# A change to a kernel

A Trainium2 kernel in raw Bass. Each change is traced through the code before it is run; then its result is given, and at the end why.

## The inputs

From the reference program:

~~~python
kernel_name = 'mk_hybrid_d1_jaxref_r8_098fc5'
~~~

The reference program's inputs, by name, type and shape:

~~~text
L0_attn_a_x: float32 [2, 1024, 128]
L0_attn_a_w_in: float32 [384, 128]
L0_attn_a_kernel_offsets: float32 [16, 16]
L0_attn_a_kernel_amplitudes: float32 [16, 16]
L0_attn_a_kernel_sharpness: float32 [16, 16]
L0_attn_b_W_in: float32 [128, 772]
L0_attn_b_conv_w: float32 [4, 512]
L0_attn_b_conv_b: float32 [512]
L0_attn_b_dt_bias: float32 [4]
L0_attn_b_A_log: float32 [4]
L0_attn_b_D: float32 [4]
L0_attn_b_norm_w: float32 [256]
L0_attn_b_W_out: float32 [256, 128]
L0_ffn_router_w: float32 [64, 128]
L0_ffn_correction_bias: float32 [64]
L0_ffn_up_w: float32 [64, 128, 64]
L0_ffn_down_w: float32 [64, 64, 128]
L0_ffn_shared_up_w: float32 [128, 256]
L0_ffn_shared_down_w: float32 [256, 128]
~~~

## The kernel

This version passes the check below. Parts that the changes do not touch are left out, as marked.

~~~python
import math
import struct
from contextlib import ExitStack
import concourse.bass as bass
from concourse import mybir
ALU = mybir.AluOpType
ACT = mybir.ActivationFunctionType
AX_X = mybir.AxisListType.X
F32 = mybir.dt.float32
BF16 = mybir.dt.bfloat16
F16 = mybir.dt.float16
F32R = mybir.dt.float32r
P = 128
D = 128
T = 2048
NT = T // P
BANK = 512
NQ = T // BANK
QT = BANK // P
LN_EPS = 1e-5
class Chain:
    def __init__(self, eng, sem, base=0):
        self.eng, self.sem, self.base, self.n = eng, sem, base, 0
    def add(self, ins):
        ins.then_inc(self.sem, 1)
        self.n += 1
        return ins
    def sync(self):
        self.eng.wait_ge(self.sem, self.base + self.n)
    def link(self, ins):
        self.add(ins)
        self.sync()
class Machine:
    def __init__(self, nc, ctx):
        self.nc, self.ctx = nc, ctx
        self.sems = []
    def sb(self, name, shape, dt=F32, ctx=None):
        return (ctx or self.ctx).enter_context(self.nc.sbuf_tensor(name, shape, dt))
    def ps(self, name, shape, dt=F32, ctx=None):
        return (ctx or self.ctx).enter_context(self.nc.psum_tensor(name, shape, dt))
    def sem(self, name):
        s = self.nc.alloc_semaphore(name=name)
        self.sems.append(s)
        return s
# ... lines 45 to 56 left out
    m.after = m.sb("after", [P, P])
# ... lines 58 to 64 left out
def constants_first(m, pool):
    m.nc.gpsimd.memset(m.ident[:], 0.0).then_inc(m.filled, 1)
    pool.wait_ge(m.filled, 1)
    pool_select(m, m.ident[:], [[-1, P]], 0, ALU.not_equal, 1.0, 1).then_inc(m.ident_made, 1)
TURN_MADE = 7
def constants_turn(m, pool):
    nc = m.nc
    for t in (m.identb, m.flip_sum, m.pick):
        nc.gpsimd.memset(t[:], 0.0).then_inc(m.turn_made, 1)
    pool.wait_ge(m.turn_made, 3)
    pool_select(m, m.pick[:], [[-32, 4], [-1, 9]], 0, ALU.not_equal, 1.0, 1).then_inc(m.turn_made, 1)
    pool_select(m, m.identb[:], [[-1, P]], 0, ALU.not_equal, 1.0, 1).then_inc(m.turn_made, 1)
    pool_select(m, m.flip_sum[:], [[1, 64]], -63, ALU.not_equal, 1.0, 1).then_inc(m.turn_made, 1)
    pool.wait_ge(m.turn_made, 6)
    pool_select(m, m.flip_sum[:], [[1, 64]], -127, ALU.not_equal, 1.0, 1).then_inc(m.turn_made, 1)
def constants_rest(m, pool):
    nc = m.nc
    for t in (m.upto, m.after, m.ones):
        nc.gpsimd.memset(t[:], 1.0).then_inc(m.filled, 1)
    pool.wait_ge(m.filled, 4)
# ... lines 85 to 94 stand in the diff
        ch.link(eng.tensor_tensor(fix, fix, x, ALU.mult))
        ch.link(eng.tensor_scalar(fix, fix, -0.5, 1.5, ALU.mult, ALU.add))
        ch.link(eng.tensor_tensor(root, root, fix, ALU.mult))
class LayerNorm:
    def __init__(self, m, tag, xn, xnT, bank):
        self.m, self.xn, self.xnT, self.bank = m, xn, xnT, bank
        self.tmp = m.sb(f"{tag}_tmp", [P, 8, NT], ctx=m.stage)
        self.stat = m.sem(f"{tag}_ln_order")
        self.var = m.sem(f"{tag}_var_ready")
        self.std = m.sem(f"{tag}_std_ready")
        self.norm = m.sem(f"{tag}_xn_ready")
        self.turned = m.sem(f"{tag}_turned")
        self.ready = m.sem(f"{tag}_xnT_ready")
    def vector(self, v, loaded=None):
        m, nc = self.m, self.m.nc
        ch = Chain(v, self.stat)
        if loaded:
            for t in range(NT):
                if t % QT == 0:
                    v.wait_ge(loaded[t // QT], 16)
# ... lines 115 to 118 left out
        mean, dif, sq, m2, var, rstd = (self.tmp[:, i, :] for i in (0, 1, 2, 3, 4, 6))
        tt, ts = nc.vector.tensor_tensor, nc.vector.tensor_scalar
        ch.add(tt(mean, me, mo, ALU.add))
        ch.add(tt(dif, me, mo, ALU.subtract))
        ch.link(tt(m2, qe, qo, ALU.add))
        ch.link(tt(sq, dif, dif, ALU.mult))
        ch.add(ts(mean, mean, 0.5, None, ALU.mult))
        ch.link(nc.vector.scalar_tensor_tensor(out=var, in0=sq, scalar=D / 4.0, in1=m2,
                                               op0=ALU.mult, op1=ALU.add))
        ts(var, var, 1.0 / D, LN_EPS, ALU.mult, ALU.add).then_inc(self.var, 1)
        v.wait_ge(self.std, 1)
        ch.link(nc.vector.reciprocal(rstd, self.tmp[:, 5, :]))
        for t in range(NT):
            ts(self.xn[:, t, :], m.x[:, t, :], mean[:, t:t + 1], rstd[:, t:t + 1],
               ALU.subtract, ALU.mult).then_inc(self.norm, 1)
    def scalar_root(self, a):
        a.wait_ge(self.var, 1)
        self.m.nc.scalar.activation(self.tmp[:, 5, :], self.tmp[:, 4, :], ACT.Sqrt).then_inc(self.std, 1)
    def scalar_quarter(self, a, q):
        a.wait_ge(self.turned, q + 1)
        self.m.nc.scalar.copy(self.xnT[:, q * BANK:(q + 1) * BANK], self.bank(q)).then_inc(self.ready, 1)
    def tensor_quarter(self, pe, q):
        pe.wait_ge(self.norm, QT * (q + 1))
        if q >= 2:
            pe.wait_ge(self.ready, q - 1)
        for k in range(QT):
            last = self.m.nc.tensor.transpose(self.bank(q)[:, k * P:(k + 1) * P],
                                              self.xn[:, QT * q + k, :], self.m.ident[:])
        last.then_inc(self.turned, 1)
E_ALL = 64
PAIRS = E_ALL // 2
HID = 64
GROUPS = 8
GE = E_ALL // GROUPS
# ... lines 153 to 157 left out
HALVES = 2
TH = T // HALVES
HT = NT // HALVES
QH = NQ // HALVES
FFN_UNITS = NPAIRS * QH
# ... lines 163 to 168 left out
LAG = 5
def allot_weights(m):
    m.wu_h, m.wu_l = (m.sb(f"wu_{k}", [D, NPAIRS, P], F32R) for k in ("high", "low"))
    m.wd_h, m.wd_l = (m.sb(f"wd_{k}", [P, NPAIRS, D], F32R) for k in ("high", "low"))
def run(program):
    for _ in program:
        pass
def weave(main, side):
    side = iter(side)
    due = next(side, None)
    for k, _ in enumerate(main):
        while due is not None and due <= k + 1:
            due = next(side, None)
# ... lines 182 to 194 stand in the diff
        self.xn, self.xnT = xn, xnT
        self.score, self.sfc, self.masked, self.struck = quarters
        self.rc = self.struck.rearrange("p (k a) e -> p k a e", a=QH)
        self.rcT = rcT if rcT is not None else self.score.rearrange("p t e -> p (t e)")
        self.guess, self.fix = (xn[:, k * HT // 2:(k + 1) * HT // 2, :].rearrange("p t (a e) -> p (t a) e", e=E_ALL)
                                for k in range(2))
# ... lines 201 to 208 stand in the diff
        self.rank = sb("rank", [P, HT, GROUPS])
        self.wsum = sb("wsum", [P, 2, HT])
class Router:
    def __init__(self, m, sb, tag):
        self.rw, self.rwT, self.cbias = sb("rw", [E_ALL, D]), sb("rwT", [D, E_ALL]), sb("cbias", [P, E_ALL])
        self.rw_in, self.cbias_in = m.sem(f"{tag}_rw_in"), m.sem(f"{tag}_cbias_in")
        self.turned, self.ready = m.sem(f"{tag}_rw_turned"), m.sem(f"{tag}_rw_ready")
    def load(self, eng, router_w, correction_bias):
        eng.dma_start(self.rw[:], router_w).then_inc(self.rw_in, 16)
        eng.dma_start(self.cbias[:], correction_bias.rearrange("(a e) -> a e", a=1).broadcast_to([P, E_ALL])
                      ).then_inc(self.cbias_in, 16)
class FfnHead:
    def __init__(self, m, tag, b, tiles, router, xh, xl, c_rows, banks, plan, entry=None, spare=False):
        self.m, self.b, self.t, self.router, self.plan, self.spare = m, b, tiles, router, plan, spare
        self.xh, self.xl, self.c_rows, self.entry = xh, xl, c_rows, entry or {}
        self.turn_bank, self.logit_bank, self.c_bank = banks
        self.norm = RowNorm(m, f"{tag}{b}", tiles.xn, b * HT, HT, first=b * HT)
        self.before = None
        def sem(name):
            return m.sem(f"{tag}{b}_{name}")
        self.turned, self.xnT_ready = sem("turned"), sem("xnT_ready")
# ... lines 230 to 235 stand in the diff
        if key in self.entry:
            eng.wait_ge(*self.entry[key])
    def sync_program(self, sp):
        b = self.b
        sp.wait_ge(self.rcT_ready, 1)
        sp.dma_start(self.c_rows[QH * b:QH * (b + 1)].rearrange("q e t -> (q e) t"), self.t.rcT).then_inc(self.rc_out, 16)
        if not self.spare:
            sp.wait_ge(self.rc_out, 16)
    def tensor_program(self, pe):
        m, nc, t, at, router = self.m, self.m.nc, self.t, self.plan, self.router
        for j in range(QH):
            yield at.turn[j]
            pe.wait_ge(self.norm.norm, QT * (j + 1))
            self.enter(pe, "turn")
            for k in range(QT):
# ... lines 251 to 264 stand in the diff
        last.then_inc(self.logits_ready, 1)
        yield at.store
        pe.wait_ge(self.rc_ready, QH if self.spare else 1)
        for k in range(QT):
            last = nc.tensor.transpose(self.c_bank[:, k * P:(k + 1) * P], t.rc[:, k, :, :].rearrange("p a e -> p (a e)"),
                                       m.ident[:])
        last.then_inc(self.rcT_done, 1)
    def scalar_program(self, a):
        nc, t, at = self.m.nc, self.t, self.plan
        yield at.var
        if not self.spare:
            self.norm.scalar_root(a)
        yield at.score
        if self.before:
            a.wait_ge(self.before.rc_out, 16)
        self.enter(a, "score")
        a.wait_ge(self.logits_ready, 1)
        score = t.score.rearrange("p t e -> p (t e)")
# ... lines 283 to 289 stand in the diff
            nc.scalar.activation(t.guess, score, ACT.Sqrt).then_inc(self.root_ready, 1)
# ... lines 291 to 297 stand in the diff
        nc, t, at = self.m.nc, self.t, self.plan
        yield at.var
        self.norm.pool_scale(pool)
        for j in range(QH):
            yield at.turn[j]
            cols = slice(j * BANK, (j + 1) * BANK)
            pool.wait_ge(self.xnT_ready, j + 1)
            nc.gpsimd.tensor_copy(self.xh[:, cols], t.xnT[:, cols]).then_inc(self.x_high, 1)
            pool.wait_ge(self.x_high, j + 1)
            nc.gpsimd.tensor_tensor(self.xl[:, cols], t.xnT[:, cols], self.xh[:, cols].bitcast(F32),
                                    ALU.subtract).then_inc(self.x_low, 1)
    def token_gains(self, v, ch):
        nc, t = self.m.nc, self.t
        total, gain, fix = t.wsum[:, 0, :], t.wsum[:, 1, :], t.top[:, :, 0]
        ch.link(nc.vector.tensor_scalar(total, total, 1.0 / ROUTE_SCALE, None, ALU.mult))
        ch.link(root_guess(self.m, ch, gain, total))
        refine_root(nc.vector, ch, gain, total, fix)
        ch.link(nc.vector.tensor_scalar(gain, gain, -0.5, None, ALU.mult))
        nc.vector.tensor_tensor(t.sfc, t.struck, gain.unsqueeze(2).broadcast_to([P, HT, E_ALL]),
                                ALU.mult).then_inc(self.c_ready, 1)
    def spare_shares(self, v, ch):
        nc, t = self.m.nc, self.t
        v.wait_ge(self.c_ready, 1)
        v.wait_ge(self.root_ready, 1)
        ch.add(nc.vector.tensor_tensor(t.sfc, t.sfc, t.guess, ALU.mult))
        v.wait_ge(self.root_ready, 2)
        ch.link(nc.vector.tensor_tensor(t.fix, t.fix, t.root, ALU.mult))
        for q in range(QH):
            cols = slice(QT * q, QT * (q + 1))
            nc.vector.scalar_tensor_tensor(out=t.rc[:, :, q, :], in0=t.fix[:, cols, :], scalar=-3.0, in1=t.sfc[:, cols, :],
                                           op0=ALU.add, op1=ALU.mult).then_inc(self.rc_ready, 1)
    def vector_program(self, v):
        nc, t, at, router = self.m.nc, self.t, self.plan, self.router
        tt, ts = nc.vector.tensor_tensor, nc.vector.tensor_scalar
        yield at.var
        self.enter(v, "var")
        self.norm.vector_variance(v, 0)
        if self.spare:
            self.norm.vector_guess(v)
        yield at.rows[0]
        self.enter(v, "rows")
        if self.spare:
# ... lines 340 to 366 stand in the diff
            nonlocal place
            place += at.every
            return place
        yield place
        ch = Chain(v, self.route)
        if self.before is None:
            v.wait_ge(router.cbias_in, 16)
        v.wait_ge(self.score_ready, 1)
        if self.spare:
# ... lines 376 to 406 stand in the diff
        ch.sync()
# ... lines 408 to 429 stand in the diff
        ch.link(ts(wsum[:, 0, :], wsum[:, 0, :], 1e-20, None, ALU.add))
        yield more()
        if self.spare:
            self.token_gains(v, ch)
            yield at.root
            self.spare_shares(v, ch)
            yield at.store
            v.wait_ge(self.rcT_done, 1)
            nc.vector.tensor_copy(t.rcT, self.c_bank).then_inc(self.rcT_ready, 1)
# ... lines 439 to 461 stand in the diff
    def __init__(self, m, tag):
        def sem(name):
            return m.sem(f"{tag}_{name}")
        self.c_in = [sem(f"c_in{k}") for k in range(C_SLOTS)]
        self.up_done, self.gate_done, self.square_done = sem("up_done"), sem("gate_done"), sem("square_done")
        self.high_done, self.low_done, self.down_done = sem("high_done"), sem("low_done"), sem("down_done")
        self.outT_ready, self.out_turned, self.x_ready = sem("outT"), sem("out_turned"), sem("x_ready")
        self.stats_taken, self.stored = sem("stats_taken"), sem("stored")
def share_rows(m, tag):
    return m.nc.dram_tensor(f"{tag}_c_rows", [NQ, E_ALL, BANK], F32).ap()
def moe_ffn(m, tag, router_w, correction_bias, c_rows, first_done=False, out=None):
    nc = m.nc
    with ExitStack() as stage:
        m.stage = stage
        def sb(name, shape, dt=F32):
            return m.sb(f"{tag}_{name}", shape, dt, stage)
        acc = m.ps(f"{tag}_acc", [P, QH, BANK], ctx=stage)
# ... lines 479 to 482 left out
        xh, xl = zip(x0, x1)
        cw = sb("cw", [P, C_SLOTS, QH, BANK])
# ... lines 485 to 487 left out
        outT = sb("outT", [P, QH, BANK])
        router = Router(m, sb, tag)
        four = sb("routing", [P, 4, HT, E_ALL])
        tiles = HeadTiles(sb, sb("xn", [P, HT, D])[:], sb("xnT", [D, TH])[:], [four[:, k, :, :] for k in range(4)])
        banks = ((misc[:, 0, :], misc[:, 1, :]), misc[:, 0, :], misc[:, 1, :])
        heads = [None if first_done and b == 0 else
                 FfnHead(m, tag, b, tiles, router, xh[b][:], xl[b][:], c_rows, banks, AMONG_UNITS) for b in range(HALVES)]
        heads[1].before = heads[0]
        u = FfnUnits(m, tag)
        class Unit:
            def __init__(self, n):
                self.n, self.b, i = n, n // FFN_UNITS, n % FFN_UNITS
                self.pp, self.j = i // QH, i % QH
                self.q = QH * self.b + self.j
                self.share = self.b * PAIRS + self.pp - SHARED if self.pp >= SHARED else None
# ... lines 503 to 516 left out
        def sp_store(sp):
            for q in range(NQ):
                yield PAIRS + 4 if q < QH else 2 * PAIRS
                sp.wait_ge(u.x_ready, q + 1)
                sp.dma_start(out[q], m.x[:, QT * q:QT * (q + 1), :]).then_inc(u.stored, 16)
            sp.wait_ge(u.stored, 16 * NQ)
        def pe_units(pe):
            def up(unit):
                n, cols = unit.n, slice(unit.j * BANK, (unit.j + 1) * BANK)
                if n % FFN_UNITS == 0 and heads[unit.b]:
                    pe.wait_ge(heads[unit.b].x_low, QH)
# ... lines 528 to 559 left out
        def act_units(a):
            def high(n):
# ... lines 562 to 564 left out
                nc.scalar.copy(act_h[:, n % PART_SLOTS, :], act[:, n % ACT_SLOTS, :]).then_inc(u.high_done, 1)
            for n in range(ALL_UNITS):
# ... lines 567 to 569 left out
                nc.scalar.activation(act[:, n % ACT_SLOTS, :], gated[:, n % GATE_SLOTS, :], ACT.Square).then_inc(u.square_done, 1)
# ... lines 571 to 574 left out
        def act_tail(a):
            for q in range(NQ):
                yield tail_place(q)
                b, j = q // QH, q % QH
                a.wait_ge(u.down_done, FFN_UNITS * (b + 1) - QH + j + 1)
                if b:
                    a.wait_ge(u.out_turned, j + 1)
                nc.scalar.copy(outT[:, j, :], acc[:, j, :]).then_inc(u.outT_ready, 1)
        def pool_units(pool):
            for n in range(ALL_UNITS):
                pool.wait_ge(u.high_done, n + 1)
                nc.gpsimd.tensor_tensor(act_l[:, n % PART_SLOTS, :], act[:, n % ACT_SLOTS, :],
                                        act_h[:, n % PART_SLOTS, :].bitcast(F32), ALU.subtract).then_inc(u.low_done, 1)
# ... lines 588 to 603 left out
        def dve_tail(v):
            for q in range(NQ):
                yield tail_place(q) + 4
                v.wait_ge(u.out_turned, q + 1)
                rows = m.x[:, QT * q:QT * (q + 1), :].rearrange("p t d -> p (t d)")
                nc.vector.tensor_tensor(rows, misc[:, q % QH, :], rows, ALU.add).then_inc(u.x_ready, 1)
# ... lines 610 to 647 left out
HD = D // HEADS
KERNELS = 16
BATCH = 2
L = T // BATCH
LT = L // P
G4 = 4
HEAD_GROUPS = HEADS // G4
# ... lines 655 to 658 left out
HALF = P // 2
# ... lines 660 to 681 left out
class Pair:
    def __init__(self, n):
        self.n, self.phase, p = n, n // PHASE_PAIRS, n % PHASE_PAIRS
        self.it, self.lh = self.phase // 2, self.phase % 2
        self.b, self.g = self.it % BATCH, self.it // BATCH
        self.hp, self.lbq, self.mh = p // 8, p % 8 // 2, p % 2
        self.lb = self.lh * (LT // 2) + self.lbq
        self.last = p == PHASE_PAIRS - 1
# ... lines 690 to 698 left out
class Slots:
    def __init__(self):
        self.start, self.end, self.n = {}, {}, 0
        for n in range(AHEAD):
            self.take(("pair", n), 2)
            if n + 1 == TURN_FIRST_AFTER:
                self.take(("maxima", 0), 1)
        for S in range(ALL_STEPS):
            pairs = pairs_of_step(S)
            for n in pairs[:1]:
                self.take(("pair", n), 2)
            if phase_out_in(S) is not None:
                self.take(("out", phase_out_in(S)), 1)
            if phase_turned_in(S) is not None:
                self.take(("maxima", phase_turned_in(S)), 1)
            for n in pairs[1:]:
                self.take(("pair", n), 2)
        self.take(("out", PHASES - 1), 1)
        self.pairs_over = self.start["maxima", PHASES - 1]
        self.out_bank = self.pairs_over % SLOTS
        self.others = [k for k in range(SLOTS) if k != self.out_bank]
# ... lines 720 to 724 left out
        at = self.start["out", phase]
        return (self.out_bank, at) if at >= self.pairs_over else (at % SLOTS, at + 1 - SLOTS)
class RowNorm:
    def __init__(self, m, tag, xn, t0, n, first=0):
        self.m, self.xn, self.tiles, self.first = m, xn, range(t0, t0 + n), first
        self.cut = slice(t0, t0 + n)
        self.tmp = m.sb(f"{tag}_tmp", [P, 7, n], ctx=m.stage)
        self.stat = m.sem(f"{tag}_ln_order")
        self.var = m.sem(f"{tag}_var_ready")
        self.std = m.sem(f"{tag}_std_ready")
        self.scale = m.sem(f"{tag}_scale_order")
        self.norm = m.sem(f"{tag}_xn_ready")
# ... lines 737 to 740 left out
    def vector_variance(self, v, base):
        m, nc = self.m, self.m.nc
        ch = Chain(v, self.stat, base)
# ... lines 744 to 746 left out
        mean, dif, sq, m2, var = (self.tmp[:, i, :] for i in range(5))
        tt, ts = nc.vector.tensor_tensor, nc.vector.tensor_scalar
# ... lines 749 to 753 left out
        ch.link(nc.vector.scalar_tensor_tensor(out=var, in0=sq, scalar=D / 4.0, in1=m2,
                                               op0=ALU.mult, op1=ALU.add))
        ts(var, var, 1.0 / D, LN_EPS, ALU.mult, ALU.add).then_inc(self.var, 1)
        self.ch = ch
    def scalar_root(self, a):
        a.wait_ge(self.var, 1)
        self.m.nc.scalar.activation(self.tmp[:, 5, :], self.tmp[:, 4, :], ACT.Sqrt).then_inc(self.std, 1)
# ... lines 761 to 763 left out
    def vector_guess(self, v):
        v.wait_ge(self.var, 1)
        root_guess(self.m, self.ch, self.tmp[:, 6, :], self.tmp[:, 4, :]).then_inc(self.std, 1)
# ... lines 767 to 771 left out
    def vector_rows(self, v, t0, n):
        m, nc = self.m, self.m.nc
        mean, rstd = self.tmp[:, 0, :], self.tmp[:, 6, :]
        for t in range(t0, t0 + n):
            k = t - self.tiles[0]
            nc.vector.tensor_scalar(self.xn[:, t - self.first, :], m.x[:, t, :], mean[:, k:k + 1], rstd[:, k:k + 1],
                                    ALU.subtract, ALU.mult).then_inc(self.norm, 1)
def attention(m, x, w_in, offsets, amplitudes, sharpness, up_w, down_w, shared_up_w, shared_down_w,
              router_w, correction_bias, c_rows, early):
    nc = m.nc
    with ExitStack() as stage:
        before = ExitStack()
# ... lines 784 to 786 left out
        def sb(name, shape, dt=F32):
            return m.sb(f"at_{name}", shape, dt, stage)
        def sem(name):
            return m.sem(f"at_{name}")
        kd = nc.dram_tensor("k_parts", [HEADS, QK_ROWS, T], BF16).ap()
        qd = nc.dram_tensor("q_parts", [HEADS, QK_ROWS, T], BF16).ap()
# ... lines 793 to 797 left out
        xn, xnT = pre("xn", [P, NT, D]), pre("xnT", [D, T])
# ... lines 799 to 832 left out
        turned, xnT_ready = sem("turned"), sem("xnT_ready")
# ... lines 834 to 859 left out
        router = Router(m, sb, "at")
# ... lines 861 to 866 left out
        head = FfnHead(m, "f1", 0, tiles, router, m.x0[0][:], m.x0[1][:], c_rows, (free, free[1], free[0]),
                       AMONG_STEPS, entry, spare=True)
# ... lines 869 to 885 left out
        def store_piece(eng, b, kind, piece, cut, out):
            at = [r for r, term in enumerate(TERMS) if term[1 - kind] == piece]
            step = at[1] - at[0] if len(at) > 1 else 1
            rows = (kd, qd)[kind][:, :, b * L:(b + 1) * L].rearrange("h (d r) l -> (h d) r l", d=HD)
            src = parts[cut, b, kind, piece, :].unsqueeze(1).broadcast_to([cut.stop - cut.start, len(at), L])
            eng.dma_start(rows[cut, at[0]:at[-1] + 1:step, :], src).then_inc(out, 16)
# ... lines 892 to 938 left out
        with nc.Block() as block:
            @block.sync
            def _(sp):
                rows = x.rearrange("b (q t p) d -> (b q) p t d", p=P, t=QT)
                for q in range(NQ):
                    sp.dma_start(m.x[:, QT * q:QT * (q + 1), :], rows[q]).then_inc(x_in[q], 16)
                pieces = list(enumerate((high_ready, mid_ready, low_ready)))
                sp.wait_ge(high_first, 2)
                for piece, ready in pieces:
                    sp.wait_ge(ready, 4 if piece else 2)
# ... lines 949 to 976 left out
                for piece, ready in pieces:
                    sp.wait_ge(ready, 8 if piece else 6)
# ... lines 979 to 986 left out
                for S in range(ALL_STEPS):
                    it, s = S // STEPS, S % STEPS
                    b, g = it % BATCH, it // BATCH
                    more = g + 1 < HEAD_GROUPS
# ... lines 991 to 1017 left out
            def pool_program(pool):
# ... lines 1019 to 1030 left out
                def low_part(n):
                    pool.wait_ge(mid_ready, n + 1)
                    tt(part(n, 2), rest[:, n % 4, :], part(n, 1), ALU.subtract).then_inc(low_ready, 1)
# ... lines 1034 to 1038 left out
                for n in range(KINDS // 2, KINDS):
                    pool.wait_ge(high_ready, n - 1)
                    tt(whole[:, n % 4, :], whole[:, n % 4, :], part(n, 0), ALU.subtract).then_inc(rest_ready, 1)
# ... lines 1042 to 1044 left out
                    tt(part(n, 2), whole[:, n % 4, :], part(n, 1), ALU.subtract).then_inc(low_ready, 1)
# ... lines 1046 to 1056 left out
                def cut_maxima(phase):
                    def piece(k):
                        return negm[:, :, k, :]
                    def top(k):
# ... lines 1061 to 1068 left out
                    nc.gpsimd.tensor_copy(piece(0), top(0)).then_inc(m_order, 1)
                    done()
                    tt(top(1), top(0), piece(0), ALU.subtract).then_inc(m_order, 1)
                    done()
                    nc.gpsimd.tensor_copy(piece(1), top(1)).then_inc(m_order, 1)
                    done()
                    tt(piece(2), top(1), piece(1), ALU.subtract).then_inc(negm_ready, 1)
                cuts = 0
                def add_rows(phase):
                    it, lh = phase // 2, phase % 2
                    c0, t0 = it // BATCH * G4 * HD, it % BATCH * LT + lh * QT
                    rows = m.x[:, t0:t0 + QT, c0:c0 + G4 * HD]
                    pool.wait_ge(slots_free, slots.end["out", phase])
                    tt(rows, rows, onorm[:].rearrange("p t h e -> p t (h e)"), ALU.add).then_inc(x_added, 1)
                cut_maxima(0)
                def split_weights(k):
# ... lines 1085 to 1090 left out
                    for a, (high, low) in enumerate(((m.wu_h, m.wu_l), (m.wd_h, m.wd_l))):
# ... lines 1092 to 1094 left out
                        tt(low[:, cut, :], src, high[:, cut, :].bitcast(F32), ALU.subtract).then_inc(raw_low, 1)
# ... lines 1096 to 1106 left out
            def tensor_program(pe):
# ... lines 1108 to 1113 left out
                def turn_rows(q):
                    pe.wait_ge(norms[q // 2].norm, QT * (q % 2 + 1))
# ... lines 1116 to 1118 left out
                def project(n):
                    pe.wait_ge(xnT_ready, n // 2 + 1)
# ... lines 1121 to 1173 left out
                def turn_outputs(phase):
                    bank, freed = slots.out(phase)
# ... lines 1176 to 1192 left out
                def biases(S, hp):
                    for piece in range(2):
                        for j in range(2):
                            half = slice(HALF * j, HALF * (j + 1))
# ... lines 1197 to 1212 left out
                pe.wait_ge(xnT_ready, NQ)
                pe.wait_ge(b_lo_ready, 1)
                more = second_batch()
# ... lines 1216 to 1263 left out
            def scalar_program(a):
# ... lines 1265 to 1269 left out
                def square(g):
                    act(gau[:, g, :], ramp[:], ACT.Square, bias=off[:, g:g + 1]).then_inc(square_ready, 1)
# ... lines 1272 to 1274 left out
                def high_part(n):
                    a.wait_ge(proj_done, n + 1)
                    nc.scalar.copy(part(n, 0), proj_bank(n)).then_inc(high_ready, 1)
# ... lines 1278 to 1281 left out
                nc.scalar.copy(wT[:, 0:2, :].rearrange("p a d -> p (a d)"), pv[:, 0:2 * D]).then_inc(w_ready, 1)
# ... lines 1283 to 1288 left out
                nc.scalar.copy(b_hi[:], s1[:, 2, :]).then_inc(b_hi_ready, 1)
# ... lines 1290 to 1296 left out
                for n in range(KINDS // 2, KINDS):
                    a.wait_ge(proj_done, n + 1)
                    nc.scalar.copy(whole[:, n % 4, :], proj_bank(n)).then_inc(whole_ready, 1)
                    nc.scalar.copy(part(n, 0), proj_bank(n)).then_inc(high_ready, 1)
                for g in range(NQ):
                    a.wait_ge(v_done, g + 1)
                    nc.scalar.copy(v_nat[:, g * QT:(g + 1) * QT, :].rearrange("p t d -> p (t d)"), v_bank(g)).then_inc(v_copied, 1)
# ... lines 1304 to 1306 left out
                def take_outputs(phase):
# ... lines 1308 to 1310 left out
                    nc.scalar.copy(oT[:], pv[:]).then_inc(oT_ready, 1)
# ... lines 1312 to 1321 left out
            def vector_program(v):
                tt, ts, stt = nc.vector.tensor_tensor, nc.vector.tensor_scalar, nc.vector.scalar_tensor_tensor
# ... lines 1324 to 1329 left out
                ts(off[:], off[:], -1.0, None, ALU.mult).then_inc(signs, 1)
# ... lines 1331 to 1333 left out
                def rows_turned(q):
                    v.wait_ge(turned, q + 1)
                    nc.vector.tensor_copy(xnT[:, q * BANK:(q + 1) * BANK], s1[:, q % 2, :]).then_inc(xnT_ready, 1)
# ... lines 1337 to 1339 left out
                tt(amp_of[:], amp_mask[:], amp[:].unsqueeze(2).broadcast_to([P, HG, 2 * HEADS]), ALU.mult).then_inc(amp_ready, 1)
                for n in range(KINDS // 2):
# ... lines 1342 to 1347 left out
                    tt(rest[:, n, :], proj_bank(n), part(n, 0), ALU.subtract).then_inc(proj_read, 1)
# ... lines 1349 to 1354 left out
                tt(b_lo[:], s1[:, 2, :], b_hi[:], ALU.subtract).then_inc(b_lo_ready, 1)
# ... lines 1356 to 1383 left out
                def add_outputs(phase):
# ... lines 1385 to 1390 left out
                    nc.vector.reciprocal(rden[:], t4[:, :, :, HD]).then_inc(o_order, 1)
# ... lines 1392 to 1397 left out
                    rows = m.x[:, t0:t0 + QT, c0:c0 + G4 * HD]
                    tt(rows, rows, onorm[:].rearrange("p t h e -> p t (h e)"), ALU.add).then_inc(x_added, 1)
# ... lines 1400 to 1438 left out
CONV = 4
CB = (INNER + 2 * STATE) // P
# ... lines 1441 to 1445 left out
def mamba(m, W_in, conv_w, conv_b, dt_bias, A_log, Dskip, norm_w, W_out):
    nc = m.nc
    with ExitStack() as stage:
        m.stage = stage
        def sb(name, shape, dt=F32):
            return m.sb(f"ss_{name}", shape, dt, stage)
        def sem(name):
            return m.sem(f"ss_{name}")
        ZD = INNER + SH
        xn, xnT = sb("xn", [P, NT, D]), sb("xnT", [D, T])
        wzd, wx = sb("wzd", [D, ZD]), sb("wx", [D, CB, P])
        NV = CONV * CB + CB + 2
        rows, cols = sb("rows", [NV, P]), sb("cols", [P, NV])
        tap = cols[:, 0:CONV * CB].rearrange("p (k b) -> p k b", k=CONV)
        cbias, normw = cols[:, CONV * CB:CONV * CB + CB], cols[:, CONV * CB + CB:NV]
# ... lines 1461 to 1502 left out
        ssq_ready, ms_ready, root_ready, rms_ready = sem("ssq_ready"), sem("ms_ready"), sem("root_ready"), sem("rms_ready")
# ... lines 1504 to 1509 left out
        with nc.Block() as block:
            @block.sync
            def _(sp):
                sp.dma_start(rows[0:CONV * CB, :], conv_w.rearrange("k (b c) -> (k b) c", c=P)).then_inc(v_loaded, 16)
                sp.dma_start(rows[CONV * CB:CONV * CB + CB, :], conv_b.rearrange("(b c) -> b c", c=P)).then_inc(v_loaded, 16)
                sp.dma_start(rows[CONV * CB + CB:NV, :], norm_w.rearrange("(b c) -> b c", c=P)).then_inc(v_loaded, 16)
                for t, src in ((dtb, dt_bias), (alog, A_log), (dsk, Dskip)):
                    sp.dma_start(t[:], src.rearrange("(a h) -> a h", a=1).broadcast_to([P, SH])).then_inc(v_loaded, 16)
# ... lines 1518 to 1524 left out
            def _(pe):
# ... lines 1526 to 1529 left out
                nc.tensor.transpose(ps[:, 7, 0:NV], rows[:], m.ident[0:NV, 0:NV]).then_inc(cols_turned, 1)
# ... lines 1531 to 1533 left out
                for n in range(NU):
                    q, blk = n // CB, n % CB
                    if blk == 0:
                        pe.wait_ge(ln.ready, q + 1)
# ... lines 1538 to 1604 left out
            def _(a):
# ... lines 1606 to 1610 left out
                nc.scalar.copy(cols[:], ps[:, 7, 0:NV]).then_inc(cols_ready, 1)
# ... lines 1612 to 1615 left out
                for n in range(NU):
# ... lines 1617 to 1619 left out
                    act(xc[:, blk, s, c0:c0 + BANK], ps[:, 2 + n % 2, :], ACT.Identity,
                        bias=cbias[:, blk:blk + 1], scale=tap[:, CONV - 1, blk:blk + 1]).then_inc(raw_ready, 1)
# ... lines 1622 to 1680 left out
            def _(pool):
# ... lines 1682 to 1691 left out
                ts = nc.gpsimd.tensor_scalar
# ... lines 1693 to 1750 left out
            def _(v):
                tt, ts, stt = nc.vector.tensor_tensor, nc.vector.tensor_scalar, nc.vector.scalar_tensor_tensor
# ... lines 1753 to 1834 left out
def hybrid_block(nc, x, w_in, offsets, amplitudes, sharpness, W_in, conv_w, conv_b, dt_bias, A_log, D_skip,
                 norm_w, W_out, router_w, correction_bias, up_w, down_w, shared_up_w, shared_down_w, out):
    with ExitStack() as ctx:
# ... lines 1838 to 1843 left out
        rows = [share_rows(m, tag) for tag in ("f1", "f2")]
# ... lines 1845 to 1878 left out
~~~

## The check

Each version is built for the chip and then run in the instruction-level simulator with its race detector on. The run must end, and the outputs must be finite and agree with the reference within bounds. A version can fail by a data race, a semaphore race, a deadlock, NaN or inf, wrong values, a read of memory that it has not written, or a refusal by the build. The simulator fills memory that was never written with NaN and refuses most reads of bytes that still belong to an earlier tile.

## Change 1, to the kernel above

~~~diff
--- before.py
+++ after.py
@@ -85,10 +85,16 @@
     pool_select(m, m.upto[:], [[1, P]], 0, ALU.is_ge, 0.0, -1).then_inc(m.made, 1)
     pool_select(m, m.after[:], [[-1, P]], -1, ALU.is_ge, 0.0, 1).then_inc(m.made, 1)
 ROOT_STEPS = 3
+RSQRT_BITS, HALF_RSQRT_BITS = 0x5F3759DF, 0x5EB759DF
+def root_shift(m, half, x):
+    bits = mybir.dt.int32
+    return m.nc.vector.tensor_scalar(half.bitcast(bits), x.bitcast(bits), 1, None, ALU.logical_shift_right)
+def root_magic(m, guess, half, magic=RSQRT_BITS):
+    bits = mybir.dt.int32
+    return m.nc.vector.tensor_scalar(guess.bitcast(bits), half.bitcast(bits), -1.0, float(magic), ALU.mult, ALU.add)
 def root_guess(m, ch, guess, x):
-    ts, bits = m.nc.vector.tensor_scalar, mybir.dt.int32
-    ch.link(ts(guess.bitcast(bits), x.bitcast(bits), 1, None, ALU.logical_shift_right))
-    return ts(guess.bitcast(bits), guess.bitcast(bits), -1.0, float(0x5F3759DF), ALU.mult, ALU.add)
+    ch.link(root_shift(m, guess, x))
+    return root_magic(m, guess, guess)
 def refine_root(eng, ch, root, x, fix):
     for _ in range(ROOT_STEPS):
         ch.link(eng.tensor_tensor(fix, root, root, ALU.mult))
@@ -182,13 +188,13 @@
     while due is not None:
         due = next(side, None)
 class HeadPlan:
-    def __init__(self, var, rows, turn, logits, score, route, every, store, root=None, newton=None):
-        self.var, self.rows, self.turn, self.logits = var, rows, turn, logits
+    def __init__(self, var, rows, turn, split, router, logits, score, route, every, store, root=None, newton=None):
+        self.var, self.rows, self.turn, self.split, self.router, self.logits = var, rows, turn, split, router, logits
         self.score, self.route, self.every, self.root, self.newton = score, route, every, root, newton
         self.store = store
-AMONG_UNITS = HeadPlan(var=1, rows=(3, 5), turn=(5, 7), logits=(10, 11, 12, 13), score=14, route=16, every=1.4,
-                       root=46, newton=48, store=56)
-AMONG_STEPS = HeadPlan(var=115, rows=(117, 117), turn=(117, 118), logits=(118, 118, 118, 118), score=118, route=119,
+AMONG_UNITS = HeadPlan(var=2, rows=(4,) * HT, turn=(4, 8), split=(1, 2), router=11, logits=(13, 14, 15, 16), score=17,
+                       route=18, every=1.8, root=54, newton=55, store=62)
+AMONG_STEPS = HeadPlan(var=115, rows=(117,) * HT, turn=(117, 118), split=(1, 1), router=118, logits=(118, 118, 118, 118), score=118, route=119,
                        every=0.3, root=128, store=129)
 class HeadTiles:
     def __init__(self, sb, xn, xnT, quarters, rcT=None):
@@ -201,8 +207,12 @@
         self.root = sb("root", [P, HT, E_ALL])[:]
         HG8 = HT * GROUPS
         self.top = sb("top", [P, HT, TOP_K])
-        self.pairA, self.pairB = sb("pairA", [P, HG8, 4]), sb("pairB", [P, HG8, 4])
-        self.quadA, self.quadB, self.quadC = (sb(f"quad{k}", [P, HG8, 2]) for k in "ABC")
+        if rcT is not None:
+            self.pairA, self.pairB = sb("pairA", [P, HG8, 4]), sb("pairB", [P, HG8, 4])
+            self.quadA, self.quadB, self.quadC = (sb(f"quad{k}", [P, HG8, 2]) for k in "ABC")
+        else:
+            self.big, self.small, self.quadC = (sb(k, [P, HG8, 2]) for k in ("big", "small", "quadC"))
+            self.quadA, self.quadB = sb("quadA", [P, HG8]), sb("quadB", [P, HG8])
         self.gbest = sb("gbest", [P, 4, HG8])
         self.gsum = sb("gsum", [P, HT, GROUPS])
         self.ahead = sb("ahead", [P, HT, GROUPS, GROUPS])
@@ -230,6 +240,7 @@
         self.x_high, self.x_low = sem("x_high"), sem("x_low")
         self.logits_ready, self.score_ready = sem("logits"), sem("score")
         self.route, self.c_ready, self.root_ready = sem("route"), sem("c_ready"), sem("root_ready")
+        self.sums_ready = sem("sums")
         self.rc_ready, self.rcT_done, self.rcT_ready = sem("rc_ready"), sem("rcT_done"), sem("rcT_ready")
         self.rc_out = m.kept if spare else sem("rc_out")
     def enter(self, eng, key):
@@ -251,14 +262,18 @@
                 last = nc.tensor.transpose(self.turn_bank[j][:, k * P:(k + 1) * P], t.xn[:, QT * j + k, :], m.ident[:])
             last.then_inc(self.turned, 1)
         for k in range(HT // 2):
-            yield at.logits[k]
             if k == 0:
+                yield at.router
                 pe.wait_ge(self.xnT_ready, QH)
+                if not self.spare:
+                    pe.wait_ge(self.x_low, QH)
                 if self.before is None:
                     pe.wait_ge(router.rw_in, 16)
                     nc.tensor.transpose(self.c_bank[:, 0:E_ALL], router.rw[:], m.ident[0:E_ALL, 0:E_ALL]
                                         ).then_inc(router.turned, 1)
-                    pe.wait_ge(router.ready, 1)
+            yield at.logits[k]
+            if k == 0 and self.before is None:
+                pe.wait_ge(router.ready, 1)
             for tile in (2 * k, 2 * k + 1):
                 last = nc.tensor.matmul(self.logit_bank[:, tile * E_ALL:(tile + 1) * E_ALL],
                                         t.xnT[:, tile * P:(tile + 1) * P], router.rwT[:], start=True, stop=True)
@@ -283,7 +298,11 @@
         if self.spare:
             nc.scalar.activation(score, self.logit_bank, ACT.Exp, scale=-1.0).then_inc(self.score_ready, 1)
         else:
-            nc.scalar.activation(score, self.logit_bank, ACT.Sigmoid).then_inc(self.score_ready, 1)
+            nc.scalar.activation(score, self.logit_bank, ACT.Sigmoid)
+            nc.scalar.activation(self.c_bank, self.logit_bank, ACT.Sigmoid).then_inc(self.score_ready, 1)
+            yield at.route
+            a.wait_ge(self.sums_ready, 1)
+            nc.scalar.copy(t.sfc.rearrange("p t e -> p (t e)"), self.logit_bank).then_inc(self.sums_ready, 1)
         yield at.root
         a.wait_ge(self.c_ready, 1)
         if self.spare:
@@ -291,7 +310,9 @@
             a.wait_ge(self.root_ready, 1)
             nc.scalar.activation(t.fix, t.guess, ACT.Square).then_inc(self.root_ready, 1)
             return
-        nc.scalar.activation(t.root, t.masked, ACT.Sqrt).then_inc(self.root_ready, 1)
+        nc.scalar.activation(t.root.rearrange("p t e -> p (t e)"), self.c_bank, ACT.Sqrt).then_inc(self.root_ready, 1)
+        a.wait_ge(self.root_ready, 1)
+        nc.scalar.activation(score, t.root.rearrange("p t e -> p (t e)"), ACT.Square).then_inc(self.root_ready, 1)
     def pool_program(self, pool):
         if not self.spare:
             return
@@ -340,27 +361,34 @@
             self.norm.vector_wait_scale(v)
         else:
             self.norm.vector_scale(v)
-        self.norm.vector_rows(v, self.b * HT, QT)
-        yield at.rows[1]
-        self.norm.vector_rows(v, self.b * HT + QT, QT)
+        for k in range(HT):
+            if k:
+                yield at.rows[k]
+            self.norm.vector_rows(v, self.b * HT + k, 1)
         for j in range(QH):
             cols = slice(j * BANK, (j + 1) * BANK)
-            yield at.turn[j]
+            yield at.turn[j] + at.split[0] - 1
             v.wait_ge(self.turned, j + 1)
             if self.before:
                 v.wait_ge(self.before.x_low, QH)
             nc.vector.tensor_copy(t.xnT[:, cols], self.turn_bank[j]).then_inc(self.xnT_ready, 1)
             if not self.spare:
-                yield at.turn[j] + 1
-                v.wait_ge(self.xnT_ready, j + 1)
-                nc.vector.tensor_copy(self.xh[:, cols], t.xnT[:, cols]).then_inc(self.x_high, 1)
+                yield at.turn[j] + at.split[0]
+                nc.vector.tensor_copy(self.xh[:, cols], self.turn_bank[j]).then_inc(self.x_high, 1)
+                yield at.turn[j] + at.split[1]
                 v.wait_ge(self.x_high, j + 1)
-                tt(self.xl[:, cols], t.xnT[:, cols], self.xh[:, cols].bitcast(F32), ALU.subtract).then_inc(self.x_low, 1)
-        yield at.logits[0]
+                tt(self.xl[:, cols], self.turn_bank[j], self.xh[:, cols].bitcast(F32), ALU.subtract).then_inc(self.x_low, 1)
+        yield at.router + at.split[0] - 1
         if self.before is None:
             v.wait_ge(router.turned, 1)
             nc.vector.tensor_copy(router.rwT[:], self.c_bank[:, 0:E_ALL]).then_inc(router.ready, 1)
-        score, sfc, masked, struck = t.score, t.sfc, t.masked, t.struck
+        score, struck = t.score, t.struck
+        if self.spare:
+            s_bank = sfc = t.sfc
+            masked, struck_from, chosen = t.masked, t.masked, t.struck
+        else:
+            s_bank, score_bank = (bank.rearrange("p (t e) -> p t e", e=E_ALL) for bank in (self.logit_bank, self.c_bank))
+            sfc, masked, struck_from, chosen = t.sfc, score_bank, s_bank, s_bank
         HG8 = HT * GROUPS
         place = at.route
         def more():
@@ -376,31 +404,64 @@
             ch.link(ts(t.root, score, 1.0, 1e30, ALU.add, ALU.min))
             ch.link(nc.vector.reciprocal(score, t.root))
             yield more()
-        ch.link(tt(sfc, score, router.cbias[:].unsqueeze(1).broadcast_to([P, HT, E_ALL]), ALU.add))
+        if self.spare:
+            ch.link(tt(sfc, score, router.cbias[:].unsqueeze(1).broadcast_to([P, HT, E_ALL]), ALU.add))
+        else:
+            tt(s_bank, score_bank, router.cbias[:].unsqueeze(1).broadcast_to([P, HT, E_ALL]),
+               ALU.add).then_inc(self.sums_ready, 1)
         yield more()
         s = sfc.rearrange("p t (g e) -> p (t g) e", g=GROUPS)
-        pairA, pairB, quadA, quadB, quadC = t.pairA, t.pairB, t.quadA, t.quadB, t.quadC
-        gbest, gsum, ahead, rank = t.gbest, t.gsum, t.ahead, t.rank
-        ch.add(tt(pairA[:], s[:, :, 0:4], s[:, :, 4:8], ALU.max))
-        ch.link(tt(pairB[:], s[:, :, 0:4], s[:, :, 4:8], ALU.min))
-        yield more()
-        ch.add(tt(quadA[:], pairA[:, :, 0:2], pairA[:, :, 2:4], ALU.max))
-        ch.add(tt(quadB[:], pairA[:, :, 0:2], pairA[:, :, 2:4], ALU.min))
-        ch.link(tt(quadC[:], pairB[:, :, 0:2], pairB[:, :, 2:4], ALU.max))
-        yield more()
-        ch.link(tt(quadB[:], quadB[:], quadC[:], ALU.max))
-        ch.add(tt(gbest[:, 0, :], quadA[:, :, 0], quadA[:, :, 1], ALU.max))
-        ch.add(tt(gbest[:, 1, :], quadA[:, :, 0], quadA[:, :, 1], ALU.min))
-        yield more()
-        ch.link(tt(gbest[:, 2, :], quadB[:, :, 0], quadB[:, :, 1], ALU.max))
-        ch.link(tt(gbest[:, 3, :], gbest[:, 1, :], gbest[:, 2, :], ALU.max))
-        ch.link(tt(gsum[:].rearrange("p t g -> p (t g)"), gbest[:, 0, :], gbest[:, 3, :], ALU.add))
-        yield more()
+        gsum, ahead, rank = t.gsum, t.ahead, t.rank
+        gsum_there = gsum
+        if self.spare:
+            pairA, pairB, quadA, quadB, quadC, gbest = t.pairA, t.pairB, t.quadA, t.quadB, t.quadC, t.gbest
+            ch.add(tt(pairA[:], s[:, :, 0:4], s[:, :, 4:8], ALU.max))
+            ch.link(tt(pairB[:], s[:, :, 0:4], s[:, :, 4:8], ALU.min))
+            yield more()
+            ch.add(tt(quadA[:], pairA[:, :, 0:2], pairA[:, :, 2:4], ALU.max))
+            ch.add(tt(quadB[:], pairA[:, :, 0:2], pairA[:, :, 2:4], ALU.min))
+            ch.link(tt(quadC[:], pairB[:, :, 0:2], pairB[:, :, 2:4], ALU.max))
+            yield more()
+            ch.link(tt(quadB[:], quadB[:], quadC[:], ALU.max))
+            ch.add(tt(gbest[:, 0, :], quadA[:, :, 0], quadA[:, :, 1], ALU.max))
+            ch.add(tt(gbest[:, 1, :], quadA[:, :, 0], quadA[:, :, 1], ALU.min))
+            yield more()
+            ch.link(tt(gbest[:, 2, :], quadB[:, :, 0], quadB[:, :, 1], ALU.max))
+            ch.link(tt(gbest[:, 3, :], gbest[:, 1, :], gbest[:, 2, :], ALU.max))
+            ch.link(tt(gsum[:].rearrange("p t g -> p (t g)"), gbest[:, 0, :], gbest[:, 3, :], ALU.add))
+            yield more()
+        else:
+            v.wait_ge(self.sums_ready, 2)
+            sp = s_bank.rearrange("p t (g e) -> p (t g) e", g=GROUPS)
+            work = self.c_bank.rearrange("p (k g e) -> p k g e", k=4, e=2)
+            big, small, quadA, quadB = work[:, 0, :, :], work[:, 1, :, :], work[:, 2, :, :], work[:, 3, :, :]
+            ch.add(tt(t.big[:], s[:, :, 0:2], sp[:, :, 4:6], ALU.max))
+            ch.add(tt(big, s[:, :, 2:4], sp[:, :, 6:8], ALU.max))
+            yield more()
+            ch.add(tt(t.small[:], s[:, :, 0:2], sp[:, :, 4:6], ALU.min))
+            ch.link(tt(small, s[:, :, 2:4], sp[:, :, 6:8], ALU.min))
+            yield more()
+            ch.add(tt(t.quadC[:], t.small[:], small, ALU.max))
+            ch.add(tt(quadB, t.big[:], big, ALU.min))
+            ch.add(tt(t.quadA[:], t.big[:, :, 0], big[:, :, 0], ALU.max))
+            ch.link(tt(quadA[:, :, 0], t.big[:, :, 1], big[:, :, 1], ALU.max))
+            yield more()
+            ch.add(tt(t.quadB[:], t.quadC[:, :, 0], quadB[:, :, 0], ALU.max))
+            ch.add(tt(quadA[:, :, 1], t.quadC[:, :, 1], quadB[:, :, 1], ALU.max))
+            ch.add(tt(t.gbest[:, 0, :], t.quadA[:], quadA[:, :, 0], ALU.max))
+            ch.link(tt(t.gbest[:, 1, :], t.quadA[:], quadA[:, :, 0], ALU.min))
+            yield more()
+            ch.link(tt(small[:, :, 0], t.quadB[:], quadA[:, :, 1], ALU.max))
+            ch.link(tt(small[:, :, 1], t.gbest[:, 1, :], small[:, :, 0], ALU.max))
+            ch.link(tt(gsum[:].rearrange("p t g -> p (t g)"), t.gbest[:, 0, :], small[:, :, 1], ALU.add))
+            gsum_there = self.c_bank[:, 0:HG8].rearrange("p (t g) -> p t g", g=GROUPS)
+            ch.link(nc.vector.tensor_copy(gsum_there, gsum[:]))
+            yield more()
         for g in range(GROUPS):
             if g:
-                ch.add(tt(ahead[:, :, g, 0:g], gsum[:, :, 0:g],
+                ch.add(tt(ahead[:, :, g, 0:g], gsum_there[:, :, 0:g],
                           gsum[:, :, g:g + 1].broadcast_to([P, HT, g]), ALU.is_ge))
-            ch.add(tt(ahead[:, :, g, g:], gsum[:, :, g:],
+            ch.add(tt(ahead[:, :, g, g:], gsum_there[:, :, g:],
                       gsum[:, :, g:g + 1].broadcast_to([P, HT, GROUPS - g]), ALU.is_gt))
             if g % 2 == 1:
                 yield more()
@@ -408,22 +469,23 @@
         ch.link(nc.vector.tensor_reduce(rank[:], ahead[:], AX_X, ALU.add))
         ch.link(ts(rank[:], rank[:], TOP_GROUPS - 0.5, None, ALU.is_lt))
         yield more()
-        ch.link(tt(masked.rearrange("p t (g e) -> p (t g) e", g=GROUPS), s,
+        ch.link(tt(struck_from.rearrange("p t (g e) -> p (t g) e", g=GROUPS),
+                   s_bank.rearrange("p t (g e) -> p (t g) e", g=GROUPS),
                    rank[:].rearrange("p t g -> p (t g)").unsqueeze(2).broadcast_to([P, HG8, GE]), ALU.mult))
         yield more()
         for k in range(HT):
-            ch.add(nc.vector.max(t.top[:, k, :], masked[:, k, :]))
+            ch.add(nc.vector.max(t.top[:, k, :], struck_from[:, k, :]))
             if k % 4 == 3:
                 yield more()
         ch.sync()
         for k in range(HT):
-            ch.add(nc.vector.match_replace(struck[:, k, :], t.top[:, k, :], masked[:, k, :], -1e30))
+            ch.add(nc.vector.match_replace(struck[:, k, :], t.top[:, k, :], struck_from[:, k, :], -1e30))
             if k % 3 == 2:
                 yield more()
         ch.sync()
-        ch.link(tt(struck, struck, masked, ALU.not_equal))
+        ch.link(tt(chosen, struck, struck_from, ALU.not_equal))
         yield more()
-        ch.link(tt(masked, score, struck, ALU.mult))
+        ch.link(tt(masked, score, chosen, ALU.mult))
         yield more()
         wsum = t.wsum
         ch.link(nc.vector.tensor_reduce(wsum[:, 0, :], masked, AX_X, ALU.add))
@@ -439,23 +501,21 @@
             return
         ch.link(nc.vector.reciprocal(wsum[:, 1, :], wsum[:, 0, :]))
         ch.link(ts(wsum[:, 0, :], wsum[:, 1, :], ROUTE_SCALE, None, ALU.mult))
-        tt(masked, masked, wsum[:, 0, :].unsqueeze(2).broadcast_to([P, HT, E_ALL]), ALU.mult).then_inc(self.c_ready, 1)
+        ch.link(tt(masked, masked, wsum[:, 0, :].unsqueeze(2).broadcast_to([P, HT, E_ALL]), ALU.mult))
+        root_shift(self.m, sfc, masked).then_inc(self.c_ready, 1)
         place = at.newton
         yield place
-        v.wait_ge(self.root_ready, 1)
-        ch.link(ts(sfc, t.root, 1e-18, None, ALU.max))
-        for k in range(0, HT, 2):
-            ch.add(nc.vector.reciprocal(sfc[:, k:k + 2, :], sfc[:, k:k + 2, :]))
-            place += 1
-            yield place
-        ch.sync()
-        ch.link(tt(sfc, sfc, masked, ALU.mult))
-        yield place + 1
-        ch.link(tt(sfc, sfc, t.root, ALU.add))
-        yield place + 2
-        ts(t.rc.rearrange("p k a e -> p a k e"), sfc.rearrange("p (a k) e -> p a k e", a=QH), 0.5, None,
-           ALU.mult).then_inc(self.rc_ready, 1)
-        yield at.newton + 9
+        v.wait_ge(self.c_ready, 1)
+        ch.link(root_magic(self.m, s_bank, sfc, HALF_RSQRT_BITS))
+        yield more()
+        v.wait_ge(self.root_ready, 2)
+        ch.link(tt(sfc, score, masked, ALU.subtract))
+        yield more()
+        ch.link(tt(s_bank, sfc, s_bank, ALU.mult))
+        yield more()
+        tt(t.rc.rearrange("p k a e -> p a k e"), t.root.rearrange("p (a k) e -> p a k e", a=QH),
+           s_bank.rearrange("p (a k) e -> p a k e", a=QH), ALU.subtract).then_inc(self.rc_ready, 1)
+        yield at.store + 1
         v.wait_ge(self.rcT_done, 1)
         nc.vector.tensor_copy(t.rcT, self.c_bank).then_inc(self.rcT_ready, 1)
 class FfnUnits:
~~~

### Trace

1. The diff, hunk by hunk.
 - `root_guess` becomes `root_shift` and `root_magic`, with a second constant `HALF_RSQRT_BITS`.
 - `HeadPlan` gains `split` and `router`; `AMONG_UNITS` gets new places.
 - `HeadTiles`: without an `rcT`, the pair tiles become `big`, `small`, `quadC` and flat `quadA`, `quadB`.
 - A new semaphore `sums_ready` per head.
 - PE: `at.router` place, an added `x_low` wait, and the `router.ready` wait moves.
 - ACT: Sigmoid also into `c_bank`, a copy of `logit_bank` into `sfc`, Sqrt from `c_bank`, a Square into `score`.
 - DVE: rows one by one; `xh` and `xl` from the turn bank; group sums, selection and Newton step in the two misc banks.

2. Arithmetic of the helper. 0x5F3759DF minus 0x00800000 is 0x5EB759DF, so the exponent drops by one and the guess is half a reciprocal root. `root_guess(m, ch, guess, x)` calls shift, link, magic on `guess` in place: the same two instructions as the removed lines. The spare path and `vector_guess` keep their meaning.

3. Tiles. `HG8` is 8*8 = 64. Attention's head uses `t.pairA` and two-wide quads; do these exist there? Its construction is not printed, but the constructor ties them to an `rcT`; the `moe_ffn` call gives none and, of the pair and quad tiles, its branch only reads `t.big`, `t.small`, `t.quadC`, `t.quadA`, `t.quadB`. In `moe_ffn`, pairs and quads took 2*1024 + 3*512 = 3584 bytes per partition; now 3*512 + 2*256 = 2048. Space falls there.

4. Turn banks held longer. `xh` and `xl` now read `self.turn_bank[j]`, that is misc 0 and 1. Could PE overwrite them first? The next writers are the router transpose into `c_bank` (misc 1) and the logits into misc 0, both after `pe.wait_ge(self.x_low, QH)`. `x_low` reaches 2 only after both `xl` operations; `xh` of quarter j precedes them through `v.wait_ge(self.x_high, j + 1)`. Each `xl` has one PSUM input and one SBUF input.

5. Places of the turn for the woven head. DVE: rows at 4, quarter 0 at 4, 5, 6, quarter 1 at 8, 9, 10, router copy at 11. PE: turn at 4 and 8, router at 11, logits at 13 to 16. PE's wait at 11 needs DVE's place 10. DVE's wait for `router.turned` at 11 needs PE's 11, whose own waits are met. Rows at 4 precede `turned` at 4 on DVE, and PE needs only norm 4 there. No cycle.

6. Scores. ACT writes `score` with no increment, then `c_bank` with `score_ready`. Is `score` visible to DVE at its later read? The Trainium skill's PSUM page calls the ScalarE queue strict FIFO, and one ACT pipeline handles both, so the second's completion stands behind the first. The later read `tt(masked, score, chosen, ALU.mult)` also follows `sums_ready` 2, another later ACT instruction. `c_bank`'s earlier reader, the `rwT` copy, is ordered by `router.ready`, logits, `logits_ready`. Without a router copy, `x_low` orders it.

7. `sums_ready`. DVE writes `s_bank` after `score_ready` and increments to 1. ACT waits 1, copies to `t.sfc`, and makes it 2. DVE waits 2. Can ACT's wait be met by its own increment? It comes after that wait, so only DVE's can meet it. Places: DVE 18, ACT 18, DVE's wait at 19.8. While ACT reads misc 0, DVE's side does nothing there.

8. Group sums. `work` is 4*64*2 = 512 columns, exactly `c_bank`; the scores under it live on in SBUF `score`. Pairs are (0,4), (1,5) in `t.big` and (2,6), (3,7) in `big`. `t.quadA` takes pairs 0 and 2, `quadA[:, :, 0]` pairs 1 and 3. Seconds are max of `quadC` and `quadB`. `gbest` 0 plus `small[:, :, 1]` is largest plus second. Every read of a fresh result is behind a `ch.link`. Each `tt` pairs one SBUF input with at most one PSUM input: `t.small` with `small`, `t.big` with `big`, `t.gbest` with `small`, `gsum_there` with `gsum`. The PSUM page's zero-read of a second PSUM input is thus avoided.

9. `gsum_there` takes columns 0 to 63 of `c_bank`, the first half of `big`, whose reads were linked earlier.

10. Selection. `struck_from` and `s_bank` are one bank, multiplied in place by SBUF `rank`; ACT's read of it ended with `sums_ready` 2. `max` reads PSUM into SBUF. `match_replace` takes `top` from SBUF and the bank as data; the PSUM page exempts that pair's inputs from the one-PSUM rule anyway. `chosen` overwrites `s_bank` after `ch.sync()`. `masked` then overwrites `c_bank`, whose `gsum_there` readers are synced.

11. Does DVE reach `c_ready` before ACT's place 54? Steps of 1.8: one after the sums, five in the group sums, four in `ahead`, one for rank, one for the mask, two in `max`, two in `match_replace`, two for chosen and masked, one after the 1e-20 add: 19. 18 + 34.2 = 52.2, so DVE emits it after main step 52, while ACT waits after 53. Had it passed 54, a cycle would threaten; it does not.

12. Newton. ACT waits `c_ready`, Sqrt of `c_bank` to `root`, waits its own 1, Square to `score`, reaching 2. DVE's last old read of `score` is before `c_ready`. Meanwhile DVE writes misc 0 by `root_magic`, and ACT reads misc 1: different banks. The shift that read misc 1 carries the `c_ready` increment itself. Then `sfc` = root² − m, times half the guess, and `rc` = root minus that, a Newton step. At m = 0: root 0, difference 0, times a finite 6e18 is 0; no NaN, so the dropped 1e-18 clamp is not needed.

13. Ending. The places are 55, 56.8, 58.6 and 60.4 for `rc`; PE stores at 62, DVE copies at 63. PE's write to `c_bank` follows `rc_ready`, behind both ACT's Sqrt (`root_ready` 2) and DVE's subtraction. `t.rcT` shares `score`; its reads are linked. Can the tail of the first half reuse misc before 63? Shared pairs exist (`pp >= SHARED`), so a half has at least 66 units if `NPAIRS` is `PAIRS` plus them, and its last down needs DVE's later gating. `tail_place` and `NPAIRS` are in left-out lines, so this rests on that reading.

14. Head 1 after head 0 in the second layer: PE's head 0 waited `rc_ready`, the last reader of misc 0. The copy out of misc 1 precedes head 1's norm rows on DVE as it did. `sfc` for head 1 is written after head 1's DVE increment, behind head 0's reads. One semaphore per head is added; the total cannot be formed.

15. Weighing. No printed line leaves an access unordered or an operand illegal. The riskiest new access is ACT's Sqrt on `c_bank` while DVE works beside it; `v.wait_ge(self.root_ready, 2)` before DVE touches that bank again closes it. What remains is the unseen tail spacing and the un-incremented Sigmoid. A pass is expected.

Verdict before the run: it passes the check (chance of passing: 76 in 100).

### Result

The version passed the check. It also gave the right result on a Trainium2 chip.

## Why change 1 passed

A near version failed with a data race:

~~~text
PsumBankConflict: PSUM bank conflict (core 0): DVE READ(f1_misc) and the earlier Activation READ(f1_misc) both use PSUM bank 7, partitions 0-31, and nothing orders them: the earlier instruction is Activation instruction #422 and engine DVE is only synchronized with Activation instructions through #416.
Prior Instruction I-10558 : ACT Activation wait:S[f11_c_ready]>=1 out=[dt.float32@f1_root_set:[[512, 128], [1, 512]]] in=[dt.float32@f1_misc_set+512:[[1024, 128], [1, 512]], 0, 1, 0] func=ActivationFunctionType.Sqrt  update:S[f11_root_ready]++1
[cut]
~~~

From that version to this one:

~~~diff
--- before.py
+++ after.py
@@ -87,8 +87,13 @@
 ROOT_STEPS = 3
 RSQRT_BITS, HALF_RSQRT_BITS = 0x5F3759DF, 0x5EB759DF
-def root_guess(m, ch, guess, x, magic=RSQRT_BITS, out=None):
-    ts, bits = m.nc.vector.tensor_scalar, mybir.dt.int32
-    ch.link(ts(guess.bitcast(bits), x.bitcast(bits), 1, None, ALU.logical_shift_right))
-    return ts((guess if out is None else out).bitcast(bits), guess.bitcast(bits), -1.0, float(magic), ALU.mult, ALU.add)
+def root_shift(m, half, x):
+    bits = mybir.dt.int32
+    return m.nc.vector.tensor_scalar(half.bitcast(bits), x.bitcast(bits), 1, None, ALU.logical_shift_right)
+def root_magic(m, guess, half, magic=RSQRT_BITS):
+    bits = mybir.dt.int32
+    return m.nc.vector.tensor_scalar(guess.bitcast(bits), half.bitcast(bits), -1.0, float(magic), ALU.mult, ALU.add)
+def root_guess(m, ch, guess, x):
+    ch.link(root_shift(m, guess, x))
+    return root_magic(m, guess, guess)
 def refine_root(eng, ch, root, x, fix):
     for _ in range(ROOT_STEPS):
@@ -497,9 +502,10 @@
         ch.link(nc.vector.reciprocal(wsum[:, 1, :], wsum[:, 0, :]))
         ch.link(ts(wsum[:, 0, :], wsum[:, 1, :], ROUTE_SCALE, None, ALU.mult))
-        tt(masked, masked, wsum[:, 0, :].unsqueeze(2).broadcast_to([P, HT, E_ALL]), ALU.mult).then_inc(self.c_ready, 1)
+        ch.link(tt(masked, masked, wsum[:, 0, :].unsqueeze(2).broadcast_to([P, HT, E_ALL]), ALU.mult))
+        root_shift(self.m, sfc, masked).then_inc(self.c_ready, 1)
         place = at.newton
         yield place
         v.wait_ge(self.c_ready, 1)
-        ch.link(root_guess(self.m, ch, sfc, masked, HALF_RSQRT_BITS, s_bank))
+        ch.link(root_magic(self.m, s_bank, sfc, HALF_RSQRT_BITS))
         yield more()
         v.wait_ge(self.root_ready, 2)
~~~

The fragile place is ACT's Sqrt of `self.c_bank`, because `masked` is that same bank for the layer's own heads. Once `c_ready` reaches 1, ACT may read it, so DVE must stay out until ACT has finished.

This version does the last DVE read first: `ch.link(tt(masked, masked, ...))`, then `root_shift(self.m, sfc, masked).then_inc(self.c_ready, 1)`. The shift's completion therefore releases ACT. What DVE runs next, `root_magic(self.m, s_bank, sfc, HALF_RSQRT_BITS)`, reads SBUF and writes the other misc bank. DVE returns to `masked` only after `v.wait_ge(self.root_ready, 2)`.

The near version incremented `c_ready` on the multiply and shifted inside `root_guess` afterwards. DVE's wait on `c_ready` was met by its own increment and held nothing back from ACT. The message names I-10558, the Sqrt waiting on `f11_c_ready`, and a DVE read of `f1_misc` in bank 7. Its DVE instruction is not printed; the shift of `masked` is the likely one. The rule comes from the message, and the PSUM page agrees: two engines on one bank and quadrant collide, reads against reads included.

The trace in hindsight. The forecast was right. Step 12 decided it, with "The shift that read misc 1 carries the c_ready increment itself". Step 15 credits only `v.wait_ge(self.root_ready, 2)`, which the near version also has; it suffices here because of the moved shift.

The recounts hold: 19 advances to 52.2, 512 columns, 3584 against 2048 bytes.

Step 6 infers completion order from a FIFO queue; that is an inference, which the run accepted. Step 13 rests on `tail_place` and `NPAIRS`, and step 14 on head 1's unseen placement; both lie in left-out lines. The result settles for this build the tail spacing and the semaphore total left open; the chip's right result is a separate observation.

To carry over. When operands move into a PSUM bank that another engine is released to read, check that the releasing increment sits on the last access to that bank, reads included, or on a later compute instruction of the same engine, and that the next access waits for the other engine.
